# A change to a kernel

A Trainium2 kernel in raw Bass for eight cores. Each change is traced through the code before it is run; then its result is given, and at the end why.

## The inputs

The reference program's inputs, by name, type and shape, before any split over the cores:

~~~text
x: float32 [64, 64, 256]
ctx_2048: float32 [64, 64, 256]
L0_xattn_ln_w: float32 [256]
L0_xattn_ln_b: float32 [256]
L0_xattn_wq: float32 [2048, 256]
L0_xattn_wq_scale: float32 []
L0_xattn_q_in_scale: float32 [256]
L0_xattn_wqx: float32 [2048, 256]
L0_xattn_wqx_scale: float32 []
L0_xattn_qx_in_scale: float32 [256]
L0_xattn_wk: float32 [1024, 256]
L0_xattn_wk_scale: float32 []
L0_xattn_k_in_scale: float32 [256]
L0_xattn_wv: float32 [1024, 256]
L0_xattn_wv_scale: float32 []
L0_xattn_v_in_scale: float32 [256]
L0_xattn_w_kv_x: float32 [2048, 256]
L0_xattn_qln_w: float32 [128]
L0_xattn_qln_b: float32 [128]
L0_xattn_kln_w: float32 [128]
L0_xattn_kln_b: float32 [128]
L0_xattn_qxln_w: float32 [128]
L0_xattn_qxln_b: float32 [128]
L0_xattn_kxln_w: float32 [128]
L0_xattn_kxln_b: float32 [128]
L0_xattn_wproj: float32 [256, 4096]
L0_xattn_proj_w_scale: float32 []
L0_xattn_proj_in_scale: float32 []
L0_xattn_proj_smooth: float32 [4096]
L0_ffn_gate_w: float32 [8, 256]
L0_ffn_w1: float32 [8, 256, 176]
L0_ffn_w3: float32 [8, 256, 176]
L0_ffn_w2: float32 [8, 176, 256]
L0_ffn_sw1: float32 [256, 352]
L0_ffn_sw3: float32 [256, 352]
L0_ffn_sw2: float32 [352, 256]
~~~

## The kernel

This version passes the check below. Parts that the changes do not touch are left out, as marked.

~~~python
from contextlib import ExitStack
import concourse.bass as bass
from concourse import mybir
F32 = mybir.dt.float32
F16 = mybir.dt.float16
BF16 = mybir.dt.bfloat16
U16 = mybir.dt.uint16
ALU = mybir.AluOpType
ACT = mybir.ActivationFunctionType
AX = mybir.AxisListType
RMAX = bass.bass_isa.ReduceOp.max
P = 128
H = 256
KC = H // P
# ... lines 15 to 20 left out
BLK = 512
# ... lines 22 to 36 left out
UP_AT = {(0, "mid"): (0,), (1, "early"): (1,), (1, "mid"): (2,), (1, "late"): (3,), (2, "early"): (4,), (2, "mid"): (5,),
         (3, "early"): (6,)}
DOWN_AT = {(1, "early"): (0,), (1, "mid"): (1,), (1, "late"): (2,), (2, "early"): (3,), (2, "mid"): (4,), (3, "early"): (5,),
           (3, "end"): (6,)}
UP_AT_DRAIN = {(0, "mid"): (0,), (0, "late"): (1,), (1, "fill"): (2,), (1, "mid"): (3,), (1, "late"): (4,), (2, "early"): (5,), (2, "late"): (6,)}
GATE_AT_DRAIN = {(0, "mid"): (0,), (1, "early"): (1,), (1, "mid"): (2,), (1, "late"): (3,), (2, "early"): (4,), (3, "early"): (5, 6)}
TANH_AT_DRAIN = {(0, "mid"): (0,), (1, "early"): (1,), (1, "mid"): (2,), (1, "late"): (3,), (2, "early"): (4,), (2, "mid"): (5,), (3, "early"): (6,)}
DOWN_AT_DRAIN = {(1, "late"): (0,), (2, "early"): (1,), (2, "late"): (2, 3), (3, "end"): (4, 5)}
UP_AT_LAST = {(0, "early"): (0, 1), (0, "mid"): (2,), (0, "late"): (3,), (1, "early"): (4,), (1, "mid"): (5,), (1, "late"): (6,)}
TANH_AT_LAST = UP_AT_LAST
GATE_AT_LAST = {(0, "early"): (0,), (0, "mid"): (1, 2), (0, "late"): (3,), (1, "early"): (4,), (1, "mid"): (5,), (1, "late"): (6,)}
DOWN_AT_LAST = {(1, "early"): (0, 1), (1, "mid"): (2,), (1, "late"): (3,), (2, "late"): (4,), (3, "end"): (5, 6)}
DEPTH = 4
def back(t, j, d):
    return t + (j - d) // 4, (j - d) % 4
def bass_xattn_moe(nc, x, cond, wqT, wkT, wvT, wqxT, wkvT, wprojT, w1T, w3T, w2, gateT, vecs, out):
    es = ExitStack()
    with es:
        def sb(name, shape, dt=F32):
            return es.enter_context(nc.sbuf_tensor(name, shape, dt))
        def sem(name):
            return es.enter_context(nc.semaphore(name))
        w_attn = sb("w_attn", [P, KC, ATTN_COLS], F16)
        w_kv = sb("w_kv", [P, KC, 2048])
        w_proj = sb("w_proj", [P, 32, H], BF16)
        w_up = sb("w_up", [P, 2, KC, 256 * NU])
        w_down = sb("w_down", [P, 2 * NU, H])
# ... lines 64 to 74 left out
        out_scale = sb("out_scale", [P, 1])
# ... lines 76 to 82 left out
        xin = sb("xin", [P, H])
        cin = sb("cin", [P, H])
        xres = sb("xres", [P, H])
# ... lines 86 to 88 left out
        yln = sb("yln", [P, H])
        zln = sb("zln", [P, H])
# ... lines 91 to 100 left out
        minus_mean = sb("minus_mean", [P, 2, 12])
        shift = sb("shift", [P, 2, 12])
        rstd = sb("rstd", [P, 2, 12])
        qkT = sb("qkT", [P, 12, P])
        vals = sb("vals", [P, 4, BLK])
        smax = sb("smax", [P, 8])
        shifted = sb("shifted", [P, 8, 64])
        ex = sb("ex", [P, 8, 64])
# ... lines 109 to 118 stand in the diff
        f_mv = sb("f_mv", [P, 2])
        f_r = sb("f_r", [P, 1])
        xn = sb("xn", [P, H])
        xnT = sb("xnT", [P, 2, KC, P])
        g_col = sb("g_col", [P, 8])
        g_sh = sb("g_sh", [P, E])
        g_ex = sb("g_ex", [P, E])
        g_sc = sb("g_sc", [P, E])
# ... lines 127 to 129 left out
        g_sel = sb("g_sel", [P, E])
        comb = sb("comb", [P, E])
        rest = sb("rest", [P, E])
        comb3 = sb("comb3", [P, 4, 32], BF16)
        combT = sb("combT", [P, P], BF16)
        combs = sb("combs", [P, 2 * NU, P])
        th = sb("th", [P, DEPTH, 2, P])
# ... lines 137 to 143 stand in the diff
        s_wkv = [sem(f"wkv_in{j}") for j in range(2)]
        s_wp = [sem(f"wproj_in{j}") for j in range(4)]
        s_up = sem("wup_in")
        in_abs_ready, in_peak_ready = sem("in_abs_ready"), sem("in_peak_ready")
        const_step = sem("const_step")
        tab_step = sem("tab_step")
        pad_zeroed = sem("pad_zeroed")
        apart = sem("apart")
        x_in, c_in, r_in, out_sent = sem("x_in"), sem("cond_in"), sem("res_in"), sem("out_sent")
        z_transposed, c_transposed = sem("z_transposed"), sem("cond_transposed")
        proj_done, qk_transposed, scores_done = sem("proj_done"), sem("qk_transposed"), sem("scores_done")
        p_transposed, pv_done, o_done = sem("p_transposed"), sem("pv_done"), sem("o_done")
        xn_transposed, gate_done, comb_transposed = sem("xn_transposed"), sem("gate_done"), sem("comb_transposed")
        spread_done, up_done, down_done = sem("spread_done"), sem("up_done"), sem("down_done")
        zT_ready, condT_ready, raw_ready, v_ready = sem("zT_ready"), sem("condT_ready"), sem("raw_ready"), sem("v_ready")
        qkT_ready, exp_done, pT_ready, cat_scaled = sem("qkT_ready"), sem("exp_done"), sem("pT_ready"), sem("cat_scaled")
# ... lines 160 to 163 left out
        stats_done, soft_step, quant_step = sem("stats_done"), sem("soft_step"), sem("quant_step")
        xhat_ready, xhat_act, xhat_pool = sem("xhat_ready"), sem("xhat_act"), sem("xhat_pool")
        o_added, ln2_step, gate_step = sem("o_added"), sem("ln2_step"), sem("gate_step")
        gated, out_ready, comb3_ready = sem("gated"), sem("out_ready"), sem("comb3_ready")
        ln1_pow, ln2_pow, rstd_step, p_ready = sem("ln1_pow"), sem("ln2_pow"), sem("rstd_step"), sem("p_ready")
        x1_kept, act_ready = sem("x1_kept"), sem("act_ready")
        def by(per, t, k):
            return max(0, min(per * t + k, per * TILES))
        def has(t, j=0):
            return 0 <= 4 * t + j < QUADS
# ... lines 174 to 187 left out
        def tanhs(f, j, place):
            if not ffn(f):
                return ()
            return (TANH_AT_LAST if last_tile(f) else TANH_AT_DRAIN if in_drain(f) else UP_AT).get((j, place), ())
        def earlier(u):
            return u + DEPTH * ((NU - 1 - u) // DEPTH)
        def downs(f, j, place):
# ... lines 195 to 202 stand in the diff
            banks = (V_BANK, P_BANK[1], P_BANK[0], H_BANK) if last_tile(f) else (H_BANK, *P_BANK) if in_drain(f) else (H_BANK,)
            return bank[banks[u % len(banks)]]
        def run(eng, step):
            for j in (0, 1, 2, 3):
                step(-1, j)
            for t in range(TILES + 2):
                for j in range(4):
                    step(t, j)
        def spread_to(f, q, a, b):
            where = (T_BANK[0], S_BANK, T_BANK[1], T_BANK[0]) if last_tile(f) else (T_BANK[0], Y_BANK, T_BANK[0], T_BANK[0])
            return bank[where[q]][:, P * a:P * b]
        block = es.enter_context(nc.Block())
        @block.sync
        def _(sp):
            sp.dma_start(vec[:, :], vecs).then_inc(s_vec, 16)
            def load_kv(h):
                for c0 in (512 * h, 1024 + 512 * h):
                    sp.dma_start(w_kv[:, :, c0:c0 + BLK], wkvT[:, c0:c0 + BLK].rearrange("(c p) n -> p c n", p=P))\
                      .then_inc(s_wkv[h], 16)
            sp.dma_start(xin[:, :], x[0:P, :]).then_inc(x_in, 16)
            sp.dma_start(cin[:, :], cond[0:P, :]).then_inc(c_in, 16)
            sp.dma_start(xres[:, :], x[0:P, :]).then_inc(r_in, 16)
            def next_input(t):
                sp.wait_ge(ln1_step, by(6, t, 3))
                sp.dma_start(xin[:, :], x[bass.ts(t + 1, P), :]).then_inc(x_in, 16)
            def condition(t):
# ... lines 229 to 235 stand in the diff
                    condition(t)
                if t < TILES - 1:
                    next_input(t)
                if t < TILES:
                    residual(t)
                sp.wait_ge(out_ready, by(1, t - 2, 1))
                sp.dma_start(out[bass.ts(t - 2, P), :], yout[:, :]).then_inc(out_sent, 16)
            next_input(0)
            sp.wait_ge(s_attn[0], 48)
            sp.wait_ge(s_attn[1], 48)
# ... lines 246 to 248 left out
            sp.dma_start(w_gate[:, :, :], gateT.rearrange("(c p) n -> p c n", p=P)).then_inc(s_wg, 16)
            for w, src in enumerate((w1T, w3T)):
                sp.dma_start(w_up[:, w, :, 0:FI], src.rearrange("(c p) n -> p c n", p=P)).then_inc(s_up, 16)
            next_input(1)
            full = FI // P
            sp.dma_start(w_down[:, 0:full, :], w2[0:full * P, :].rearrange("(c p) n -> p c n", p=P)).then_inc(s_wd, 16)
            sp.dma_start(w_down[0:FI - full * P, full, :], w2[full * P:FI, :]).then_inc(s_wd, 16)
# ... lines 256 to 258 left out
            sp.wait_ge(out_sent, 16 * TILES)
        @block.gpsimd
        def _(pool):
            done = [0]
            def made(instruction):
                instruction.then_inc(const_step, 1)
                done[0] += 1
                pool.wait_ge(const_step, done[0])
# ... lines 267 to 274 left out
            def load_proj(j):
                pool.dma_start(w_proj[:, 8 * j:8 * j + 8, :], wprojT[1024 * j:1024 * j + 1024, :]
                               .rearrange("(c p) n -> p c n", p=P)).then_inc(s_wp[j], 16)
            made(pool.memset(minus_half[:, :], -0.5))
            load_attn(0, TQ, wqT, 0, 1024)
            load_attn(0, TK, wkT, 0, 512)
            def identity(m):
                made(pool.memset(m[:, :], 0.0))
                made(pool.affine_select(out=m[:, :], in_=m[:, :], compare_op=ALU.not_equal, fill=1.0, base=0,
                                        pattern=[[-1, P]], channel_multiplier=1))
            identity(ident)
            def expert_band(q):
                rows = expert_rows[32 * q:32 * q + 32, :]
                made(pool.affine_select(out=rows, in_=rows, compare_op=ALU.is_ge, fill=0.0, base=0,
                                        pattern=[[1, 2 * NU * P]], channel_multiplier=-I))
                made(pool.affine_select(out=rows, in_=rows, compare_op=ALU.is_ge, fill=0.0, base=I - 1,
                                        pattern=[[-1, 2 * NU * P]], channel_multiplier=I))
            def setup_later(t, j):
                if (t, j) == (-1, 0):
                    made(pool.memset(eps_head[:, :, :], P * EPS))
                    pool.wait_ge(ln1_pow, 2)
                    pool.wait_ge(in_abs_ready, 1)
                    pool.partition_all_reduce(in_peak[:, :], in_abs[:, :], P, RMAX).then_inc(in_peak_ready, 1)
                    pool.wait_ge(in_peak_ready, 1)
                if (t, j) == (-1, 1):
                    load_attn(0, TV, wvT, 0, 512)
                    load_self(1)
# ... lines 302 to 309 stand in the diff
                if (t, j) == (0, 2):
                    load_proj(2)
                    load_proj(3)
                if (t, j) == (0, 3):
                    made(pool.memset(expert_rows[:, :], 1.0))
                    expert_band(0)
                if (t, j) == (1, 0):
# ... lines 317 to 322 left out
                if (t, j) == (1, 2):
                    made(pool.memset(tri[:, :, :], 1.0))
                    pool.wait_ge(p_ready, by(4, t, j))
                    made(pool.affine_select(out=tri[:, :, :], in_=tri[:, :, :], compare_op=ALU.is_ge, fill=0.0, base=-1,
                                            pattern=[[1, E], [-1, E]], channel_multiplier=0))
                    made(pool.memset(comb3[:, :, :], 0.0))
                    made(pool.memset(comb3[:, 0, E:NE], 0.5))
            def power(s, dst, src, per, t, k):
                pool.tensor_scalar(dst, src, 1.0, EPS, ALU.mult, ALU.add).then_inc(s, 1)
                pool.wait_ge(s, by(per, t, k + 1))
                pool.tensor_tensor(dst, dst, minus_half[:, 0:1], ALU.pow).then_inc(s, 1)
            def step(t, j):
# ... lines 335 to 351 left out
                if has(t, j):
# ... lines 353 to 355 left out
                    t2, j2 = back(t, j, 2)
                    pool.wait_ge(xhat_ready, by(4, t2, j2 + 1))
                    pool.wait_ge(xhat_act, by(4, t2, j2 + 1))
# ... lines 359 to 383 left out
                t1, j1 = back(t, j, 1)
                if has(t1, j1):
                    pool.wait_ge(exp_done, by(4, t1, j1 + 1))
                    pool.wait_ge(soft_step, by(16, t1, 4 * j1 + 4))
                    t2, j2 = back(t, j, 2)
                    pool.wait_ge(p_transposed, by(4, t2, j2 + 1))
# ... lines 390 to 394 left out
                weigh("late")
                if has(t + 1) and j == 0:
                    pool.wait_ge(ln1_step, by(6, t + 1, 2))
                    pool.sem_inc(apart, 1)
                    power(ln1_pow, ln_r[:, :], ln_mv[:, 1:2], 4, t + 1, 0)
                if has(t + 1) and j == 1:
                    pool.wait_ge(ln1_step, by(6, t + 1, 5))
# ... lines 402 to 408 stand in the diff
                setup_later(t, j)
            run(pool, step)
        @block.scalar
        def _(act):
            act.wait_ge(const_step, 1)
            act.activation(g_ex[:, :], minus_half[:, 0:E], ACT.Exp)
            act.wait_ge(tab_step, 1)
            def step(t, j):
                b = j % 2
                t1, j1 = back(t, j, 1)
                t2, j2 = back(t, j, 2)
                cross1 = j1 >= 2
                def evac_T(blk):
                    ln = (V_KXLN if cross1 else V_KLN) if blk == 0 else (V_QXLN if cross1 else V_QLN)
                    act.wait_ge(qk_transposed, by(12, t1, 3 * j1 + blk + 1))
                    if blk == 0:
                        act.wait_ge(scores_done, by(4, t2, j2 + 1))
                    tb = T_BANK[blk % 2]
                    act.activation(qkT[:, 4 * blk:4 * blk + 4, :].rearrange("p a b -> p (a b)"), bank[tb][:, :],
                                   ACT.Identity, scale=ln_scale[:, (ln - V_QLN) // 2:(ln - V_QLN) // 2 + 1],
                                   bias=vec[:, ln + 1:ln + 2]).then_inc(qkT_ready, 1)
                def evac_raw(blk):
                    act.wait_ge(proj_done, by(16, t, 4 * j + blk + 1))
                    act.wait_ge(qk_transposed, by(12, t2, 3 * j2 + blk + 1))
                    act.activation(raw[:, b, 4 * blk:4 * blk + 4, :].rearrange("p a b -> p (a b)"),
                                   bank[P_BANK[blk % 2]][:, :], ACT.Copy).then_inc(raw_ready, 1)
                def evac_values():
# ... lines 436 to 442 stand in the diff
                    if q == 0:
                        act.wait_ge(act_ready, by(NU, t - 3, NU))
                    n = min(4, 2 * NU - 4 * q)
# ... lines 446 to 460 stand in the diff
                    f = t - 2
                    for u in tanhs(f, j, place):
                        act.wait_ge(up_done, by(NU, f, u + 1))
                        if u >= DEPTH:
                            act.wait_ge(gated, by(14, f, 2 * (u - DEPTH) + 1))
                        else:
                            act.wait_ge(gated, by(14, f - 1, 2 * earlier(u) + 1))
# ... lines 468 to 471 left out
                if has(t1, j1):
# ... lines 473 to 475 left out
                if has(t1, j1):
# ... lines 477 to 479 left out
                if has(t1, j1):
                    evac_T(2)
                if ffn(t - 2) and not last_tile(t - 2) and j == 1:
                    spread_out(1)
                tanh("early")
                if ffn(t - 1) and j == 3:
                    act.wait_ge(xn_transposed, by(1, t - 1, 1))
                    act.wait_ge(up_done, by(NU, t - 3, NU))
                    act.activation(xnT[:, (t - 1) % 2, :, :].rearrange("p c n -> p (c n)"), bank[T_BANK[0]][:, 0:H],
                                   ACT.Copy).then_inc(xnT_ready, 1)
# ... lines 490 to 499 stand in the diff
                    act.wait_ge(xqkv_step, by(8, t, 1))
                    for c in range(KC):
                        last = act.activation(zT[:, c, :], bank[T_BANK[0]][:, c * P:c * P + P], ACT.Identity,
                                              scale=vec[:, V_LNW + c:V_LNW + c + 1], bias=vec[:, V_LNB + c:V_LNB + c + 1])
                    last.then_inc(zT_ready, 1)
                if has(t) and j == 0:
                    act.wait_ge(c_transposed, by(1, t, 1))
# ... lines 507 to 514 stand in the diff
                    act.activation(combT[:, :], bank[T_BANK[1]][:, 0:64].bitcast(BF16), ACT.Copy).then_inc(combT_ready, 1)
                if has(t1, j1):
                    act.wait_ge(soft_step, by(16, t1, 4 * j1 + 2))
                    act.wait_ge(p_ready, by(4, t2, j2 + 1))
# ... lines 519 to 526 stand in the diff
                    spread_out(2)
                tanh("mid")
                if ffn(t - 2) and not last_tile(t - 2) and j == 0:
                    spread_out(0)
                if j == 0:
                    evac_values()
                if ffn(t - 1) and j == 3:
                    act.wait_ge(gate_step, by(17, t - 1, 2))
                    act.activation(g_ex[:, :], g_sh[:, :], ACT.Exp).then_inc(gexp_done, 1)
                if ffn(t - 2) and not last_tile(t - 2) and j == 1:
                    spread_out(2)
                if ffn(t - 2) and j == (1 if last_tile(t - 2) else 2):
                    spread_out(3)
                if has(t, j):
                    act.wait_ge(rstd_step, by(44, t, 11 * j + 11))
                    for h in range(4, 8):
# ... lines 543 to 549 stand in the diff
        def _(dve):
            dve.memset(w_up[:, :, :, FI:256 * NU], 0.0).then_inc(pad_zeroed, 1)
            dve.memset(w_down[96:128, 2 * NU - 1, :], 0.0).then_inc(pad_zeroed, 1)
            dve.wait_ge(s_vec, 16)
            in_scales = vec[:, V_IN:V_IN + 8].rearrange("p (a c) -> p a c", c=KC)
            dve.tensor_reduce(in_abs[:, :], in_scales, AX.X, ALU.max, apply_absolute_value=True).then_inc(in_abs_ready, 1)
            dve.reciprocal(inv_in[:, :], vec[:, V_IN:V_IN + 8])
            dve.reciprocal(inv_smooth[:, :], vec[:, V_SMOOTH:V_SMOOTH + 32])
            dve.tensor_scalar(ln_scale[:, :], vec[:, V_QLN:V_QLN + 8:2], float(P) ** 0.5, None, ALU.mult)
            dve.tensor_tensor(out_scale[:, :], vec[:, V_PW:V_PW + 1], vec[:, V_PI:V_PI + 1], ALU.mult).then_inc(tab_step, 1)
            def tables():
# ... lines 561 to 572 left out
                dve.wait_ge(const_step, 4)
# ... lines 574 to 602 left out
            def quantise(s, t, src, mask, dst, per, k, wait_dst):
# ... lines 604 to 614 left out
                def pull():
                    dve.wait_ge(s, by(per, t, k + 4))
                    wait_dst()
                    dve.tensor_tensor(dst, src, mask, ALU.subtract).then_inc(s, 1)
                return clip, binade, magic, push, pull
            def step(t, j):
                b = j % 2
                t1, j1 = back(t, j, 1)
                t2, j2 = back(t, j, 2)
                t3, j3 = back(t, j, 3)
                flat = "p a b -> p (a b)"
                def nothing():
# ... lines 627 to 637 stand in the diff
                    dve.wait_ge(raw_ready, by(12, t, 3 * j + blk + 1))
                    if blk == 0:
                        dve.wait_ge(rstd_step, by(44, t2, 11 * j2 + 11))
                    for h in range(4 * blk, 4 * blk + 4):
                        last = dve.bn_stats(stats[:, b, h, :], raw[:, b, h, :])
                    if blk == 2:
                        last.then_inc(stats_done, 1)
# ... lines 645 to 652 left out
                def finish(f):
                    dve.wait_ge(down_done, by(NU, f, NU))
                    if not last_tile(f):
                        dve.wait_ge(x1_kept, by(1, f, 1))
                    dve.wait_ge(out_sent, by(16, f - 1, 16))
                    dve.tensor_tensor(yout[:, :], bank[Y_BANK][:, 0:H], (x1 if last_tile(f) else x1keep)[:, :], ALU.add)\
# ... lines 659 to 664 left out
                sc = bank[S_BANK][:, :].rearrange("p (g t) -> p g t", t=64)
                def gate_unit(place):
                    fu = t - 2
                    for u in gates(fu, j, place):
# ... lines 669 to 673 left out
                        gated_u = gu[:, u % DEPTH, :, :].rearrange(flat)
                        dve.scalar_tensor_tensor(gated_u, th[:, u % DEPTH, :, :].rearrange(flat), 1.0, up_bank(fu, u)[:, 0:256],
# ... lines 676 to 683 left out
                def first_inputs():
                    for i, ty in enumerate((TK, TQ, TV)):
                        scaled_input(ty).then_inc(first_in, 1)
                        dve.wait_ge(first_in, 8 * i + 1)
                        for part in quantise(first_in, 0, xs[:, ty].rearrange(flat), xm[:, ty].rearrange(flat),
                                             xq[:, ty].rearrange(flat), 8, 8 * i + 1, nothing):
# ... lines 690 to 699 left out
                if has(t) and j == 0:
                    xclip, xbinade, xmagic, xpush, xpull = quantise(
                        xx_step, t, xs[:, 3].rearrange(flat), xm[:, 3].rearrange(flat),
                        xq[:, 3].rearrange(flat), 8, 1, nothing)
# ... lines 704 to 707 left out
                due = ffn(t - 2) and j == 0
                def rank_greater():
                    if due:
                        dve.wait_ge(gate_step, by(17, t - 2, 5))
                        dve.tensor_tensor(g_gt[:, :, :], sc_f, sc_e, ALU.is_gt).then_inc(gate_step, 1)
                def rank_equal():
                    if due:
# ... lines 715 to 721 stand in the diff
                    if due:
                        dve.wait_ge(gate_step, by(17, t - 2, 8))
                        dve.tensor_tensor(g_gt[:, :, :], g_gt[:, :, :], g_eq[:, :, :], ALU.add).then_inc(gate_step, 1)
                def rank_sum():
                    if due:
                        dve.wait_ge(gate_step, by(17, t - 2, 9))
                        dve.tensor_reduce(g_rank[:, :], g_gt[:, :, :], AX.X, ALU.add).then_inc(gate_step, 1)
# ... lines 729 to 755 left out
                    if due:
                        dve.wait_ge(gate_step, by(17, t - 2, 16))
                        dve.tensor_copy(comb3[:, 1, 0:E], rest[:, :]).then_inc(gate_step, 1)
                def weights_low():
                    if due:
                        dve.wait_ge(gate_step, by(17, t - 2, 17))
                        dve.tensor_tensor(comb3[:, 2, 0:E], rest[:, :], comb3[:, 1, 0:E], ALU.subtract).then_inc(comb3_ready, 1)
# ... lines 763 to 769 stand in the diff
                if routing:
                    dve.wait_ge(ln2_pow, by(2, f, 2))
                    dve.wait_ge(xn_transposed, by(1, f - 1, 1))
                    dve.tensor_scalar(xn[:, :], x1[:, :], f_mv[:, 0:1], f_r[:, :], ALU.subtract, ALU.mult).then_inc(ln2_step, 1)
                rank_ahead()
                magic()
                rank_sum()
# ... lines 777 to 809 left out
                if has(t1, j1):
                    dve.wait_ge(scores_done, by(4, t1, j1 + 1))
                    dve.tensor_reduce(smax[:, :], sc, AX.X, ALU.max).then_inc(soft_step, 1)
                weights_middle()
                if has(t1, j1):
                    dve.wait_ge(soft_step, by(16, t1, 4 * j1 + 1))
                    dve.wait_ge(exp_done, by(4, t2, j2 + 1))
                    dve.tensor_tensor(shifted[:, :, :], sc, smax[:, :].unsqueeze(2).broadcast_to([P, 8, 64]),
                                      ALU.subtract).then_inc(soft_step, 1)
# ... lines 819 to 841 left out
                if has(t1, j1):
                    dve.wait_ge(exp_done, by(4, t1, j1 + 1))
                    dve.wait_ge(p_ready, by(4, t2, j2 + 1))
                    dve.tensor_reduce(rsum[:, :], ex[:, :, :], AX.X, ALU.add).then_inc(soft_step, 1)
# ... lines 846 to 853 left out
                if has(t1, j1):
                    dve.wait_ge(soft_step, by(16, t1, 4 * j1 + 3))
                    dve.reciprocal(rinv[:, :], rsum[:, :]).then_inc(soft_step, 1)
# ... lines 857 to 868 left out
                if routing:
                    dve.wait_ge(gate_step, by(17, f, 3))
                    dve.reciprocal(g_col[:, 2:3], g_col[:, 1:2]).then_inc(gate_step, 1)
                    dve.wait_ge(gate_step, by(17, f, 4))
                    dve.tensor_scalar(g_sc[:, :], g_ex[:, :], g_col[:, 2:3], None, ALU.mult).then_inc(gate_step, 1)
                if ffn(t - 2) and not in_drain(t - 2) and j == 3:
                    finish(t - 2)
# ... lines 876 to 897 stand in the diff
        @block.tensor
        def _(pe):
            pe.wait_ge(const_step, 3)
            def transposes(dst, src, n):
                for i in range(n):
                    last = nc.tensor.transpose(bank[dst][:, i * P:i * P + P], src(i), ident[:, :])
                return last
            def step(t, j):
                b = j % 2
                t1, j1 = back(t, j, 1)
                t2, j2 = back(t, j, 2)
                t3, j3 = back(t, j, 3)
                cross = j >= 2
                def transpose_qk(blk):
                    pe.wait_ge((xhat_ready, xhat_act, xhat_pool)[blk], by(4, t1, j1 + 1))
                    if blk == 0:
                        pe.wait_ge(qkT_ready, by(12, t2, 3 * j2 + 3))
# ... lines 915 to 926 left out
                    elif blk == 1:
                        pe.wait_ge(pT_ready, by(4, t3, j3 + 1))
                    else:
                        pe.wait_ge(qkT_ready, by(12, t1, 3 * j1 + 1))
                    tb = bank[T_BANK[blk % 2]]
                    by_head = tb[:, :].rearrange("p (g b h s) -> p g h b s", g=2, b=2, h=2)
                    for i in range(4):
                        dst = tb[:, i * P:i * P + P] if blk == 0 else by_head[:, i // 2, i % 2]
                        last = nc.tensor.transpose(dst, raw[:, 1 - b, 4 * blk + i, :], ident[:, :])
                    last.then_inc(qk_transposed, 1)
                def project(blk):
                    if blk == 0:
                        pe.wait_ge(raw_ready, by(12, t1, 3 * j1 + 3))
                        if j == 0 and t == 0:
                            pe.wait_ge(first_in, 8)
                        elif j == 0:
# ... lines 943 to 947 left out
                        elif t == 0:
                            pe.wait_ge(s_attn[j], 48)
                    elif blk == 1:
# ... lines 951 to 956 left out
                        pe.wait_ge(v_ready, by(4, t1, j1 + 1))
# ... lines 958 to 961 left out
                    dst = bank[P_BANK[blk % 2]][:, :]
                    if cross and blk in (0, 3):
                        c0 = (1024 if blk == 3 else 0) + 512 * (j % 2)
                        for c in range(KC):
                            last = nc.tensor.matmul(dst, condT[:, c, :], w_kv[:, c, c0:c0 + BLK],
                                                    start=(c == 0), stop=(c == KC - 1))
                    else:
                        h = j % 2
                        ty, c0 = {0: (TK, 512 * h), 3: (TV, 512 * h)}.get(blk, (TX if cross else TQ, 1024 * h + 512 * (blk - 1)))
                        at = QKV_AT[ty] + c0
                        for c in range(KC):
                            for part in range(2):
# ... lines 974 to 991 stand in the diff
                    if last_tile(fu):
                        pe.wait_ge(xnT_ready, by(1, fu, 1))
                        if u in (1, 2, 3):
                            pe.wait_ge(gated, by(14, fu - 1, (12, 10, 14)[u - 1]))
                        elif u > 3:
                            pe.wait_ge(gated, by(14, fu, 2 * (u - 3)))
                    elif u == 0:
                        pe.wait_ge(gate_step, by(17, fu, 2))
                    elif in_drain(fu) and u == 1:
                        pe.wait_ge(raw_ready, by(12, TILES - 1, 12))
                    elif in_drain(fu) and u == 2:
                        pe.wait_ge(v_ready, by(4, TILES - 1, 4))
                    else:
                        pe.wait_ge(gated, by(14, fu, 2 * (u - 2 if in_drain(fu) else u)))
                    for w in range(2):
                        for ch in range(2):
                            dst = up_bank(fu, u)[:, 256 * w + P * ch:256 * w + P * ch + P]
                            at = 256 * u + P * ch
                            for c in range(KC):
                                last = nc.tensor.matmul(dst, w_up[:, w, c, at:at + P], xnT[:, fu % 2, c, :],
                                                        start=(c == 0), stop=(c == KC - 1))
                    last.then_inc(up_done, 1)
                def down(fu, u):
# ... lines 1015 to 1017 left out
                    elif u == 0:
                        pe.wait_ge(combs_ready, by(NB, fu, 2))
                    for ch in range(2):
                        last = nc.tensor.matmul(bank[Y_BANK][:, 0:H], act_ff[:, u % DEPTH, ch, :], w_down[:, 2 * u + ch, :],
                                                start=(u == 0 and ch == 0), stop=(u == NU - 1 and ch == 1))
                    last.then_inc(down_done, 1)
                def spread(q):
                    if q == 0:
                        pe.wait_ge(combT_ready, by(1, t - 2, 1))
                        pe.wait_ge(qkT_ready, by(12, t1, 3 * j1 + 3))
# ... lines 1028 to 1035 stand in the diff
                        pe.wait_ge(combs_ready, by(NB, t - 2, 1))
                        pe.wait_ge(qkT_ready, by(12, t1, 3 * j1 + 3))
                    elif q == 3:
                        pe.wait_ge(combs_ready, by(NB, t - 2, 1 if last_tile(t - 2) else 3))
                        pe.wait_ge(qkT_ready, by(12, t1, 3 * j1 + 3))
                        if has(t + 1):
                            pe.wait_ge(zT_ready, by(1, t + 1, 1))
                    for i in range(4 * q, min(4 * q + 4, 2 * NU)):
# ... lines 1044 to 1046 left out
                def feed(place):
                    for u in ups(t - 2, j, place):
                        up(u)
                    for u in downs(t - 2, j, place):
                        down(t - 2, u)
                if (t, j) == (2, 1):
                    pe.wait_ge(s_wd, 32)
                if (t, j) == (1, 3):
# ... lines 1055 to 1061 stand in the diff
                if has(t1, j1):
                    transpose_qk(0)
                if has(t, j):
                    project(1)
                if has(t1, j1):
                    transpose_qk(1)
                if has(t, j):
                    project(2)
                if has(t1, j1):
                    transpose_qk(2)
                feed("early")
                if ffn(t - 1) and j == 3:
                    pe.wait_ge(ln2_step, by(3, t - 1, 3))
                    pe.wait_ge(combs_ready, by(NB, t - 2, NB))
                    pe.wait_ge(qkT_ready, by(12, t1, 3 * j1 + 3))
                    transposes(T_BANK[0], lambda i: xn[:, i * P:i * P + P], 2).then_inc(xn_transposed, 1)
                if has(t2, j2):
                    pe.wait_ge(p_ready, by(4, t2, j2 + 1))
                    pe.wait_ge(qkT_ready, by(12, t1, 3 * j1 + 2))
# ... lines 1081 to 1088 stand in the diff
                                                    qkT[:, 4 + 2 * g + bt, :],
                                                    qkT[:, g, 64 * bt:64 * bt + 64], start=True, stop=True)
                    last.then_inc(scores_done, 1)
                if has(t + 1) and j == 2:
                    pe.wait_ge(ln1_step, by(6, t + 1, 6))
                    pe.wait_ge(qkT_ready, by(12, t1, 3 * j1 + 3))
                    transposes(T_BANK[0], lambda i: zln[:, i * P:i * P + P], 2).then_inc(z_transposed, 1)
                if has(t, j):
                    project(3)
                if has(t) and j == 0:
                    pe.wait_ge(c_in, by(16, t, 16))
# ... lines 1100 to 1107 stand in the diff
                        pe.wait_ge(gated, by(14, t - 2, 14))
                    for c in range(KC):
                        end = nc.tensor.matmul(logits(t - 1), xnT[:, (t - 1) % 2, c, :], w_gate[:, c, :],
                                                start=(c == 0), stop=(c == KC - 1))
                    end.then_inc(gate_done, 1)
                if ffn(t - 2) and j == 3:
                    feed("end")
                feed("mid")
                if ffn(t - 2) and j == 0:
                    pe.wait_ge(comb3_ready, by(1, t - 2, 1))
                    pe.wait_ge(pT_ready, by(4, t2, j2 + 1))
                    nc.tensor.transpose(bank[T_BANK[1]][:, 0:64].bitcast(BF16), comb3[:, :, :].rearrange("p a b -> p (a b)"),
                                        ident16[:, :]).then_inc(comb_transposed, 1)
# ... lines 1121 to 1135 stand in the diff
                    spread(1)
                    if last_tile(t - 2):
                        spread(2)
# ... lines 1139 to 1147 stand in the diff
    import concourse.bacc as bacc
    from concourse.bass_utils import run_bass_kernel_spmd
    pre = "L0_xattn_"
    ff = "L0_ffn_"
    a = {k: np.asarray(v) for k, v in a.items()}
    def turned(w):
        return np.ascontiguousarray(w.T)
    def inner(w, s):
        return np.ascontiguousarray(np.concatenate([np.transpose(w, (1, 0, 2)).reshape(H, E * I), s], axis=1))
# ... lines 1157 to 1165 left out
    shared = {
# ... lines 1167 to 1169 left out
        "w2": np.ascontiguousarray(np.concatenate([a[ff + "w2"].reshape(E * I, H), a[ff + "sw2"]], axis=0)),
        "gateT": turned(a[ff + "gate_w"]), "vecs": vecs,
    }
    def token_share(v, core):
        return v.reshape(-1, H)[core * TILES * P:(core + 1) * TILES * P]
# ... lines 1175 to 1178 left out
    out = nc.dram_tensor("out", (TILES * P, H), F32, kind="ExternalOutput").ap()
# ... lines 1180 to 1183 left out
~~~

## The check

Each version is built for the chip and then run in the instruction-level simulator with its race detector on. The run must end, and the outputs must be finite and agree with the reference within bounds. A version can fail by a data race, a semaphore race, a deadlock, NaN or inf, wrong values, a read of memory that it has not written, or a refusal by the build. The simulator fills memory that was never written with NaN and refuses most reads of bytes that still belong to an earlier tile.

## Change 1, to the kernel above

~~~diff
--- before.py
+++ after.py
@@ -109,10 +109,10 @@
         rsum = sb("rsum", [P, 8])
         rinv = sb("rinv", [P, 8])
         probs = sb("probs", [P, 4, P])
-        pT = sb("pT", [P, 4, 2, P])
+        pT = sb("pT", [P, 4, P])
         cat = sb("cat", [P, 8, P], BF16)
         catm = sb("catm", [P, 8, P], BF16)
-        catq = sb("catq", [P, 8, P], BF16)
+        catq = sb("catq", [P, 32, P], BF16)
         x1 = sb("x1", [P, H])
         x1keep = sb("x1keep", [P, H])
         f_stat = sb("f_stat", [P, 6])
@@ -137,7 +137,8 @@
         gu = sb("gu", [P, DEPTH, 2, P])
         act_ff = sb("act_ff", [P, DEPTH, 2, P])
         yout = sb("yout", [P, H])
-        bank = [es.enter_context(nc.psum_tensor(f"bank{i}", [P, 512], F32)) for i in range(8)]
+        banks = es.enter_context(nc.psum_tensor("bank", [P, 8, 512], F32))
+        bank = [banks[:, i, :] for i in range(8)]
         P_BANK, T_BANK, S_BANK, V_BANK, H_BANK, Y_BANK = (0, 1), (2, 3), 4, 5, 6, 7
         s_vec, s_wd, s_wg = sem("vec_in"), sem("wdown_in"), sem("wgate_in")
         s_attn = [sem(f"wattn_in{j}") for j in range(4)]
@@ -195,8 +196,8 @@
             if not ffn(f):
                 return ()
             return (DOWN_AT_LAST if last_tile(f) else DOWN_AT_DRAIN if in_drain(f) else DOWN_AT).get((j, place), ())
-        def values_bank(t, half):
-            return bank[Y_BANK if half and t < 2 else V_BANK]
+        def value_heads(lc):
+            return banks[:, S_BANK:V_BANK + 1, 64 * lc:64 * lc + 64]
         def logits(f):
             return bank[S_BANK][:, 0:E] if last_tile(f) else bank[H_BANK][:, 256:256 + E]
         def up_bank(f, u):
@@ -229,7 +230,7 @@
                 sp.wait_ge(c_transposed, by(1, t - 1, 1))
                 sp.dma_start(cin[:, :], cond[bass.ts(t, P), :]).then_inc(c_in, 16)
             def residual(t):
-                sp.wait_ge(o_added, by(4, t - 1, 4))
+                sp.wait_ge(o_added, by(1, t - 1, 1))
                 sp.dma_start(xres[:, :], x[bass.ts(t, P), :]).then_inc(r_in, 16)
             def tile_loads(t):
                 if t < TILES:
@@ -302,8 +303,6 @@
                 if (t, j) == (-1, 2):
                     load_attn(2, TX, wqxT, 0, 1024)
                     load_attn(3, TX, wqxT, 1024, 1024)
-                if (t, j) == (0, 0):
-                    made(pool.memset(pT[:, :, :, :], 0.0))
                 if (t, j) == (0, 1):
                     load_proj(0)
                     load_proj(1)
@@ -402,7 +401,7 @@
                     pool.sem_inc(apart, 1)
                     power(ln1_pow, ln_r[:, :], ln_mv[:, 1:2], 4, t + 1, 2)
                 if ffn(t - 1) and not last_tile(t - 1) and j == 3:
-                    pool.wait_ge(o_added, by(4, t - 1, 4))
+                    pool.wait_ge(o_added, by(1, t - 1, 1))
                     pool.wait_ge(out_ready, by(1, t - 2, 1))
                     pool.sem_inc(apart, 1)
                     pool.tensor_copy(x1keep[:, :], x1[:, :]).then_inc(x1_kept, 1)
@@ -436,7 +435,7 @@
                     if not has(t, j):
                         return
                     act.wait_ge(proj_done, by(16, t, 4 * j + 4))
-                    act.wait_ge(pv_done, by(8, t - 1, 2 * j + 2))
+                    act.wait_ge(pv_done, by(4, t - 1, j + 1))
                     sc = sigma[:, TV:TV + 1] if j < 2 else 1.0
                     act.activation(vals[:, j, :], bank[P_BANK[1]][:, :], ACT.Copy, scale=sc).then_inc(v_ready, 1)
                 def spread_out(q):
@@ -446,15 +445,14 @@
                     act.wait_ge(spread_done, by(NB, t - 2, q + 1))
                     act.activation(combs[:, 4 * q:4 * q + n, :].rearrange("p c n -> p (c n)"),
                                    spread_to(t - 2, q, 0, n), ACT.Copy).then_inc(combs_ready, 1)
-                def scale_cat(half):
+                def scale_cat():
                     if not has(t2, j2):
                         return
-                    act.wait_ge(pv_done, by(8, t2, 2 * j2 + half + 1))
+                    act.wait_ge(pv_done, by(4, t2, j2 + 1))
                     t3, j3 = back(t, j, 3)
                     act.wait_ge(quant_step, by(20, t3, 5 * j3 + 5))
-                    for i in range(4):
-                        lc = 4 * half + i
-                        last = act.activation(cat[:, lc, :], values_bank(t, half)[:, i * P:i * P + P], ACT.Copy,
+                    for lc in range(8):
+                        last = act.activation(cat[:, lc, :].rearrange("p (b s) -> p b s", b=2), value_heads(lc), ACT.Copy,
                                               scale=inv_smooth[:, 8 * j2 + lc:8 * j2 + lc + 1])
                     last.then_inc(cat_scaled, 1)
                 def tanh(place):
@@ -490,10 +488,9 @@
                 if has(t2, j2):
                     act.wait_ge(p_transposed, by(4, t2, j2 + 1))
                     t3, j3 = back(t, j, 3)
-                    act.wait_ge(pv_done, by(8, t3, 2 * j3 + 2))
-                    tb = bank[T_BANK[1]][:, :].rearrange("p (g n) -> p g n", g=4)
-                    act.activation(pT[0:64, :, 0, :], tb[0:64], ACT.Copy)
-                    act.activation(pT[64:128, :, 1, :], tb[64:128], ACT.Copy).then_inc(pT_ready, 1)
+                    act.wait_ge(pv_done, by(4, t3, j3 + 1))
+                    act.activation(pT[:, :, :].rearrange("p g n -> p (g n)"), bank[T_BANK[1]][:, :], ACT.Copy)\
+                       .then_inc(pT_ready, 1)
                 if has(t + 1) and j == 2:
                     act.wait_ge(z_transposed, by(1, t + 1, 1))
                     act.wait_ge(xx_step, by(8, t, 1))
@@ -507,8 +504,6 @@
                     act.wait_ge(proj_done, by(16, t - 1, 16))
                     act.activation(condT[:, :, :].rearrange("p c n -> p (c n)"), bank[T_BANK[0]][:, 0:H],
                                    ACT.Copy).then_inc(condT_ready, 1)
-                if j == 0:
-                    scale_cat(0)
                 if ffn(t - 2) and j == 0:
                     act.wait_ge(comb_transposed, by(1, t - 2, 1))
                     act.wait_ge(spread_done, by(NB, t - 3, NB))
@@ -519,8 +514,6 @@
                     act.activation(ex[:, :, :], shifted[:, :, :], ACT.Exp, scale=SCALE).then_inc(exp_done, 1)
                 if j > 0:
                     evac_values()
-                if j > 0:
-                    scale_cat(0)
                 if last_tile(t - 2) and j == 0:
                     spread_out(0)
                     spread_out(1)
@@ -543,7 +536,7 @@
                         last = act.activation(raw[:, b, h, :], raw[:, b, h, :], ACT.Identity, scale=rstd[:, b, h:h + 1],
                                               bias=shift[:, b, h:h + 1])
                     last.then_inc(xhat_act, 1)
-                scale_cat(1)
+                scale_cat()
                 tanh("late")
             run(act, step)
         @block.vector
@@ -627,11 +620,10 @@
                     return None
                 clip = binade = magic = push = pull = nothing
                 if has(t3, j3):
-                    t4, j4 = back(t, j, 4)
                     clip, binade, magic, push, pull = quantise(
                         quant_step, t3, cat[:, :, :].rearrange(flat), catm[:, :, :].rearrange(flat),
-                        catq[:, :, :].rearrange(flat), 20, 5 * j3,
-                        lambda: dve.wait_ge(o_done, by(4, t4, j4 + 1)))
+                        catq[:, 8 * j3:8 * j3 + 8, :].rearrange(flat), 20, 5 * j3,
+                        lambda: dve.wait_ge(o_done, by(1, t3 - 1, 1)))
                 def head_stats(blk):
                     if not has(t, j):
                         return
@@ -715,7 +707,7 @@
                         dve.tensor_tensor(g_eq[:, :, :], sc_f, sc_e, ALU.is_equal).then_inc(gate_step, 1)
                 def rank_before():
                     if due:
-                        dve.wait_ge(const_step, 18)
+                        dve.wait_ge(const_step, 17)
                         dve.wait_ge(gate_step, by(17, t - 2, 7))
                         dve.tensor_tensor(g_eq[:, :, :], g_eq[:, :, :], tri[:, :, :], ALU.mult).then_inc(gate_step, 1)
                 def rank_ahead():
@@ -763,7 +755,7 @@
                 rank_greater()
                 rank_equal()
                 if has(t3, j3):
-                    dve.wait_ge(cat_scaled, by(8, t3, 2 * j3 + 2))
+                    dve.wait_ge(cat_scaled, by(4, t3, j3 + 1))
                 clip()
                 rank_before()
                 binade()
@@ -876,22 +868,17 @@
                 xpull()
                 xhi()
                 xlo()
-                if has(t3, j3):
-                    dve.wait_ge(o_done, by(4, t3, j3 + 1))
-                    if j3 == 0:
-                        dve.wait_ge(r_in, by(16, t3, 16))
-                    else:
-                        dve.wait_ge(o_added, by(4, t3, j3))
-                    if j3 == 3:
-                        dve.wait_ge(x1_kept, by(1, t3 - 1, 1))
-                    dst = x1 if j3 == 3 else xres
-                    dve.scalar_tensor_tensor(dst[:, :], bank[S_BANK][:, 0:H], out_scale[:, :], xres[:, :],
+                if has(t3) and j3 == 3:
+                    dve.wait_ge(o_done, by(1, t3, 1))
+                    dve.wait_ge(r_in, by(16, t3, 16))
+                    dve.wait_ge(x1_kept, by(1, t3 - 1, 1))
+                    dve.scalar_tensor_tensor(x1[:, :], bank[S_BANK][:, 0:H], out_scale[:, :], xres[:, :],
                                              ALU.mult, ALU.add).then_inc(o_added, 1)
                 gate_unit("late")
                 if last_tile(t - 2) and j == 3:
                     finish(t - 2)
                 if ffn(f) and j == 2:
-                    dve.wait_ge(o_added, by(4, f, 4))
+                    dve.wait_ge(o_added, by(1, f, 1))
                     dve.wait_ge(ln2_pow, by(2, f - 1, 1))
                     norm_stats(ln2_step, 3, f, 0, x1, f_stat, f_mv)
             run(dve, step)
@@ -974,18 +961,18 @@
                                 last = nc.tensor.matmul(dst, xp[:, ty, part, c, :], w_attn[:, c, at:at + BLK],
                                                         start=(c == 0 and part == 0), stop=(c == KC - 1 and part == 1))
                     last.then_inc(proj_done, 1)
-                def values(half):
-                    if half == 0:
-                        pe.wait_ge(pT_ready, by(4, t2, j2 + 1))
-                        pe.wait_ge(v_ready, by(4, t2, j2 + 1))
-                        pe.wait_ge(cat_scaled, by(8, t3, 2 * j3 + 2))
-                    else:
-                        pe.wait_ge(cat_scaled, by(8, t2, 2 * j2 + (0 if t < 2 else 1)))
-                    for i in range(2):
-                        g = 2 * half + i
-                        last = nc.tensor.matmul(values_bank(t, half)[:, 256 * i:256 * i + 256], vals[:, j2, g * P:g * P + P],
-                                                pT[:, g, :, :].rearrange("p b (h s) -> p h b s", h=2),
-                                                start=True, stop=True)
+                def values():
+                    pe.wait_ge(pT_ready, by(4, t2, j2 + 1))
+                    pe.wait_ge(v_ready, by(4, t2, j2 + 1))
+                    pe.wait_ge(cat_scaled, by(4, t3, j3 + 1))
+                    pe.wait_ge(soft_step, by(16, t1, 4 * j1 + 2))
+                    if j3 == 3:
+                        pe.wait_ge(o_added, by(1, t3, 1))
+                    for g in range(4):
+                        for b in range(2):
+                            rows = slice(64 * b, 64 * b + 64)
+                            last = nc.tensor.matmul(bank[S_BANK + b][:, P * g:P * g + P], vals[rows, j2, g * P:g * P + P],
+                                                    pT[rows, g, :], start=True, stop=True)
                     last.then_inc(pv_done, 1)
                 def up(u):
                     fu = t - 2
@@ -1028,8 +1015,6 @@
                         pe.wait_ge(xnT_ready, by(1, t - 2, 1))
                         if has(t):
                             pe.wait_ge(condT_ready, by(1, t, 1))
-                    elif q == 1 and t == 2:
-                        pe.wait_ge(cat_scaled, by(8, 1, 4))
                     elif q == 1 and not last_tile(t - 2):
                         pe.wait_ge(out_ready, by(1, t - 3, 1))
                     elif q == 2 and not last_tile(t - 2):
@@ -1055,7 +1040,7 @@
                     pe.wait_ge(s_wg, 16)
                 if (t, j) == (2, 0):
                     pe.wait_ge(s_up, 32)
-                    pe.wait_ge(const_step, 18)
+                    pe.wait_ge(const_step, 17)
                     pe.wait_ge(pad_zeroed, 2)
                 if has(t, j):
                     project(0)
@@ -1081,8 +1066,8 @@
                     transposes(T_BANK[1], lambda i: probs[:, i, :], 4).then_inc(p_transposed, 1)
                 if has(t1, j1):
                     pe.wait_ge(qkT_ready, by(12, t1, 3 * j1 + 3))
-                    t4, j4 = back(t, j, 4)
-                    pe.wait_ge(o_added, by(4, t4, j4 + 1))
+                    pe.wait_ge(cat_scaled, by(4, t3, j3 + 1))
+                    pe.wait_ge(o_added, by(1, t3, 1) if j3 == 3 else by(1, t3 - 1, 1))
                     for g in range(4):
                         for bt in range(2):
                             last = nc.tensor.matmul(bank[S_BANK][:, P * g + 64 * bt:P * g + 64 * bt + 64],
@@ -1100,8 +1085,6 @@
                     pe.wait_ge(qkT_ready, by(12, t1, 3 * j1 + 3))
                     transposes(T_BANK[0], lambda i: cin[:, i * P:i * P + P], 2).then_inc(c_transposed, 1)
                 feed("fill")
-                if has(t2, j2):
-                    values(0)
                 if ffn(t - 1) and j == 3:
                     pe.wait_ge(xnT_ready, by(1, t - 1, 1))
                     if not last_tile(t - 1):
@@ -1121,15 +1104,16 @@
                 if ffn(t - 2) and not last_tile(t - 2) and j == 1:
                     spread(2)
                 if has(t2, j2) and j == 3:
-                    values(1)
-                if has(t3, j3):
-                    pe.wait_ge(quant_step, by(20, t3, 5 * j3 + 5))
+                    values()
+                if has(t3) and j3 == 3:
+                    pe.wait_ge(quant_step, by(20, t3, 20))
                     if t3 == 0:
-                        pe.wait_ge(s_wp[j3], 16)
+                        for q in range(4):
+                            pe.wait_ge(s_wp[q], 16)
                     pe.wait_ge(soft_step, by(16, t1, 4 * j1 + 2))
-                    for i in range(8):
-                        last = nc.tensor.matmul(bank[S_BANK][:, 0:H], catq[:, i, :], w_proj[:, 8 * j3 + i, :],
-                                                start=(i == 0), stop=(i == 7))
+                    for i in range(32):
+                        last = nc.tensor.matmul(bank[S_BANK][:, 0:H], catq[:, i, :], w_proj[:, i, :],
+                                                start=(i == 0), stop=(i == 31))
                     last.then_inc(o_done, 1)
                 if ffn(t - 2) and j == 0:
                     spread(0)
@@ -1139,9 +1123,12 @@
                         down(t - 3, NU - 1)
                 if ffn(t - 2) and j == (1 if last_tile(t - 2) else 2):
                     spread(3)
+                if j == 2:
+                    feed("late")
                 if has(t2, j2) and j != 3:
-                    values(1)
-                feed("late")
+                    values()
+                if j != 2:
+                    feed("late")
             run(pe, step)
 def kernel(**a):
     import numpy as np
~~~

### Trace

1. The hunks, in order.
 - Buffers: `pT` goes from [P,4,2,P] to [P,4,P], and `catq` from [P,8,P] to [P,32,P] BF16.
 - PSUM: eight tensors become one `banks` [P,8,512], and `bank[i]` becomes a view of it.
 - `values_bank` becomes `value_heads(lc)`, spanning banks 4 and 5.
 - SP `residual` waits on `o_added` once per tile, not four times.
 - Pool: the `pT` memset goes, which is one `const_step` fewer. The `x1keep` wait is recounted.
 - ACT: `evac_values`, the `pT` copy and `scale_cat` use `pv_done` at 4 per tile. `scale_cat` runs once per step, at its end.
 - DVE: `quantise` writes slot `8*j3` of `catq` under `o_done` at 1 per tile. `const_step` 18 becomes 17. `cat_scaled` goes to 4 per tile. The residual add happens only at `j3 == 3`. The second-norm wait on `o_added` is recounted.
 - PE: `values()` issues eight K=64 matmuls into banks 4 and 5. The spread wait for t == 2 goes. `const_step` becomes 17. The scores wait on `cat_scaled` and `o_added`. The output projection runs once per tile over 32 chunks. The order of `feed("late")` and `values()` changes.

2. Space. `pT` loses 4*128*4 = 2048 bytes per partition, and `catq` gains 24*128*2 = 6144, so net growth is 4096 bytes. Several declarations are left out, so the total cannot be formed. PSUM takes 8*512*4 = 16384 bytes, exactly eight banks of 2 KiB, as before.

3. Layout of the values. Does the output match `cat`? `pT[rows, g, :]` has columns (h s). The result for batch b lands in bank 4+b at columns 128g + 64h + s. With lc = 2g+h that is 64*lc + s. `value_heads(lc)` reads [P, 2, 64] as (b, s), and the destination is `"p (b s) -> p b s"`. These agree. The old code put rows 0:64 in b=0 and rows 64:128 in b=1, and zeros filled the remainder. The new row slices skip those zeros, so the removed memset has no reader left.

4. Row tiles. Rows 0:64 and rows 64:128 are different row tiles, and the Trainium skill's PSUM page says different row tiles may not write one bank together. The loop sends b=0 only to bank 4 and b=1 only to bank 5. Each output is 128 columns inside one bank. Before these, the full-height scores matmuls write bank 4, but `pe.wait_ge(soft_step, by(16, t1, 4 * j1 + 2))` requires DVE to have read those scores. That separates them.

5. `const_step`. One `made` is removed at (0,0). Both waits at 18 become 17. The waits at 1, 3 and 4 concern instructions issued before (0,0), and they stay valid as far as the printed lines show.

6. `pv_done` and `cat_scaled` counts. Head (0,0) reaches `values()` at step (0,2), giving `pv_done` 1. ACT's `scale_cat()` at (0,2) waits by(4,0,1) = 1 and gives `cat_scaled` 1. At (0,3), t3,j3 = (0,0), so scores wait for 1, and DVE waits for 1 before `clip()`. `values()` at (0,3) waits `cat_scaled` 1 as well. ACT issues that increment at the end of its (0,2), so no cycle appears. `evac_values` for slot j waits by(4,t-1,j+1), the previous tile's use of that slot. This closes.

7. `catq`. Slot `8*j3` is rewritten a tile later. The wait is `o_done` by(1, t3-1, 1), the projection that read the previous tile. For t3=1, j3=0, at step (1,3), the value is 1. The projection of tile 0 is issued at (1,2), so the order is right if PE gets there.

8. The tile of the projection. `has(t3) and j3 == 3`: back(t, j, 3) gives j3 = (j-3)%4, which is 3 only for j=2, with t3 = t + (-1)//4 = t-1. So tile 0 is projected at step (1,2). In PE's text that block comes after the scores block of the same step.

9. Scores at (1,2). Is the `o_added` wait satisfiable? The line is `pe.wait_ge(o_added, by(1, t3, 1) if j3 == 3 else by(1, t3 - 1, 1))`. At (1,2), t3=0 and j3=3, so the value is by(1,0,1) = 1. The guard `has(t1, j1)` is for head (1,1). `next_input(1)` loads x tile 2, so there are at least three tiles, and the guard is true. PE therefore waits for `o_added >= 1`.

10. Who raises `o_added` to 1? The only increment is DVE's `scalar_tensor_tensor(x1...)` under `has(t3) and j3 == 3`, first at DVE step (1,2). It follows `dve.wait_ge(o_done, by(1, t3, 1))`, that is `o_done >= 1`. `o_done` is incremented only by the last of the 32 projection matmuls, issued by PE in step (1,2) after the scores. PE is stopped at the scores wait. So PE waits for DVE, which waits for a PE instruction behind PE's own wait.

11. Could anything earlier supply the count? At (0,2), t3=-1 and `has(t3)` is false, so nothing is projected, and the scores wait there is by(1,-1,1)=0. At (0,3), (1,0) and (1,1) the else branch gives by(1,t3-1,1): t3 = 0, so 0 each. No `o_done` precedes (1,2). The old wait was for the head four back, by(4,0,3)=3 at this place, already projected one step earlier. The new one names the projection not yet issued.

12. The other new `o_added` wait, inside `values()` with j3 == 3, is for by(1,t3,1) too. At j=2 `values()` stands after the projection, so that one could be met. The else branch at (1,3) gives by(1,0,1)=1, also after the projection. Only the scores branch is early.

13. Other places, briefly. Before (1,2), bank 4 is used by scores, DVE reads, values and ACT reads, ordered by `scores_done`, `soft_step`, `pv_done` and `cat_scaled`. Bank 5 is used by values and ACT only, under the same pair. The ACT read over two banks is one instruction on a legal memory. The removed `q == 1 and t == 2` wait applies after the stop, and values no longer use bank 7.

14. Weighing. The cycle at (1,2) is independent of timing and comes in the second tile. No printed earlier access is unordered, and no printed operand is illegal. The forecast is that PE stops for ever at the scores of step (1,2), with DVE waiting on `o_done`.

Verdict before the run: it deadlocks (chance of passing: 2 in 100).

### Result

The version deadlocked.

~~~text
DeadlockException: Deadlock detected!
simulate(): machine quiescent with 38 timeline(s) still parked — deadlock:
  Core 0: DVE waits for PE, PE waits for DVE.
  Core 0: DVE is stuck at I-2091 (TensorReduce, kernel.py:804): scores_done (Sem128) is 5 and must be >= 6. PE I-3415 (Matmult, kernel.py:1073) would add 1, but comes 7 instructions after I-3408, where PE is stuck; 10 more instructions would add to it.
  Core 0: PE is stuck at
~~~

## Trying a fix

Steps 9 to 11 found it: in step (1,2) PE's scores wait for `o_added` 1. DVE stands earlier than step 10 says, at I-2091, with `scores_done` 5 of 6 for head (1,1). The scores must wait for tile `t3 - 1` only. The printed message is cut at PE's semaphore.

~~~diff
--- before.py
+++ after.py
@@ -1068,5 +1068,5 @@
                     pe.wait_ge(qkT_ready, by(12, t1, 3 * j1 + 3))
                     pe.wait_ge(cat_scaled, by(4, t3, j3 + 1))
-                    pe.wait_ge(o_added, by(1, t3, 1) if j3 == 3 else by(1, t3 - 1, 1))
+                    pe.wait_ge(o_added, by(1, t3 - 1, 1))
                     for g in range(4):
                         for bt in range(2):
~~~

At j = 2 the scores now wait for the projection issued four steps earlier, and at j = 3 for the one issued in the step before. `cat_scaled` still orders the values' bank 4 reads. The new projection follows the scores through `soft_step`, and `values()` keeps its wait for the add. The risk is a later race or stop that this deadlock hid, or a left-out wait with an old count; the printed counts close. Chance of passing: 88 in 100.

The patched version passed the check.

The run confirms that the program ends with no race reported and values within bounds; it was not run on a chip. The patch cures the fault: the scores keep a wait for the last read of a projection in bank 4, and no longer one for a projection behind them. It gives up no overlap and no part of the change. The printed lines show no other place to mend. The change's other hunks were not tested alone.

## Why change 1 failed

The rule is from the code: a wait must not need, directly or through another engine, an instruction that stands behind it on its own queue. Before the change the scores of step (1,2) waited for the residual add of head (0,2), `by(4, 0, 3)` = 3, whose projection PE had issued at step (1,1). A chip would hang too (not run), since the Trainium skill's page on hangs lists unsatisfiable semaphore waits as a cause.

The trace in hindsight. The forecast was right, and by the real cause. Steps 9 and 10 decided it. Recounted, step 11's zeros at (0,2), (0,3), (1,0) and (1,1) and the old value 3 hold, as does step 12's finding that `values()` at j = 2 follows the projection. Step 14 needs one correction, which the first try makes: DVE stops before it reaches its wait on `o_done`. Step 1 misreads one hunk: SP's `residual` waited on `o_added` once per tile before the change too, and only the count it asks for goes from four per tile to one. The patched version keeps all the rest, so the doubts over row tiles, `catq` reuse and `const_step` 17 raise nothing in the simulator; that settles nothing about the chip. Step 2 left the space total open and step 5 relied on printed lines only; the patched version was built and ran with both as they are.

To carry over. When per-head work is merged into one block per tile, place each wait on its result against the block's position in the engine's own step, and recount the wait for the first step in which the block runs.
